# A change to a kernel

A Trainium2 kernel in raw Bass. Each change is traced through the code before it is run; then its result is given, and at the end why.

## The inputs

From the reference program:

~~~python
kernel_name = 'mk_xattn_ffn_d1_seqx_r8_11b690'
~~~

The reference program's inputs, by name, type and shape:

~~~text
x: float32 [64, 128, 128]
ctx_1024: float32 [64, 77, 128]
L0_xattn_Wk: float32 [128, 128]
L0_xattn_Wv: float32 [128, 128]
L0_xattn_bv: float32 [128]
L0_xattn_Wq: float32 [128, 128]
L0_xattn_bq: float32 [128]
L0_xattn_Wo: float32 [128, 128]
L0_xattn_bo: float32 [128]
L0_ffn_w1s: float32 [128, 512]
L0_ffn_w2s: float32 [128, 512]
L0_ffn_w3s: float32 [512, 128]
L0_ffn_W1: float32 [8, 128, 512]
L0_ffn_W2: float32 [8, 128, 512]
L0_ffn_W3: float32 [8, 512, 128]
L0_ffn_Wg: float32 [128, 8]
~~~

## The kernel

This version passes the check below. Parts that the changes do not touch are left out, as marked.

~~~python
from collections import namedtuple
from contextlib import ExitStack
import numpy as np
import concourse.bass as bass
from concourse import mybir
F32 = mybir.dt.float32
F32R = mybir.dt.float32r
BF16 = mybir.dt.bfloat16
I32 = mybir.dt.int32
ALU = mybir.AluOpType
ACT = mybir.ActivationFunctionType
AX = mybir.AxisListType
P = 128
B, K, D = 64, 77, 128
G = 4
NG = B // G
E, F = 8, 512
NK = F // P
TOK = B * P
R = 2 * P
# ... lines 21 to 23 left out
ROW = 2 * D + 1
PAD_TILES = TOK // R + 1
LIST_TILES = E * PAD_TILES + 1
RING = 8
PERIOD = 4
ENTRIES = PERIOD * SINGLES
STAGES = 4
LATE = 4
# ... lines 32 to 36 left out
UP_BANKS = ((0, 4), (2, 3))
T_BANKS = (7, 1)
LAST_BANKS = (1, 5, 6, 7)
NOWHERE = 4 * TOK
QUOTA = (0,) * 2 + (4,) * 10 + (3,) * 4
HALVES = (2,) * 4 + (1,) * 8 + (0,) * 4
Step = namedtuple("Step", "n lap slot")
def step(h, off, ring):
    lap, slot = divmod(off, ring)
    return Step(h * ring + off, h + lap, slot)
def is_single(t):
    return t.slot % PERIOD == PERIOD - 1 or isinstance(t.n, int) and t.n == TILES - 1
def entry(t):
    return ENTRIES - 1 if isinstance(t.n, int) and t.n == TILES - 1 else t.n
def landed(slot, laps):
    return (16 if slot % PERIOD == PERIOD - 1 else 32) * laps
def later_than(s, k):
    return not isinstance(s.n, int) or s.n >= k
def chunks(i):
    first = sum(QUOTA[:i])
    return range(first, first + QUOTA[i])
def halves(i):
    first = sum(HALVES[:i])
# ... lines 60 to 62 left out
def xattn_moe(nc, x, ctx_t, keys_in, values_in, w1s, w2s, w3s, W1, W2, W3, out):
# ... lines 64 to 67 left out
    with ExitStack() as stack:
# ... lines 69 to 72 left out
        bank = [stack.enter_context(nc.psum_tensor(f"bank{i}", [P, 512], F32)) for i in range(6)]
# ... lines 74 to 76 left out
        w3 = sb("w3", [P, (E + 1) * NK * D])
# ... lines 78 to 83 left out
        xh = [sb(f"xh{i}", [P, R], F32R) for i in range(2)]
        xl = [sb(f"xl{i}", [P, R], F32R) for i in range(2)]
# ... lines 86 to 96 left out
        ident = identwg[:, 0:P]
# ... lines 98 to 100 left out
        pad_i = sb("pad_i", [1, E], I32)
# ... lines 102 to 117 left out
        te = sb("te", [1, ENTRIES], I32)
        to = sb("to", [1, ENTRIES], I32)
        with ExitStack() as early:
            def eb(name, shape, dt=F32):
                return early.enter_context(nc.sbuf_tensor(name, shape, dt))
            raw = [eb(f"raw{i}", [P, F]) for i in range(2)]
# ... lines 124 to 158 left out
            stage = [eb(f"stage{i}", [P, G * ROW]) for i in range(STAGES)]
        w12_t = [sb(f"w12_t{i}", [P, 4 * F], F32R) for i in range(2)]
        ws_raw = sg[1][:, 0:2 * F]
# ... lines 162 to 164 left out
        def pair_entries(table):
            return table[:, :].rearrange("p (c s) -> p c s", s=PERIOD)[:, 0:PAIRS // (PERIOD - 1), 0:PERIOD - 1]
        def single_entries(table):
            return table[:, :].rearrange("p (c s) -> p c s", s=PERIOD)[:, :, PERIOD - 1]
        spent = res[:, :, :].rearrange("p b d -> p (b d)")
        w3_t = [spent[:, i * F:(i + 1) * F] for i in range(2)]
        row_in = [spent[:, 2 * F + i * 2 * ROW:2 * F + (i + 1) * 2 * ROW].rearrange("p (j c) -> p j c", j=2)
                  for i in range(RING)]
        y_part = spent[:, 0:LATE * G * D]
        out_at = 2 * F + RING * 2 * ROW
        pair_out = [t[:, i * R:(i + 1) * R] for t in row_buf for i in range(2)]
        single_out = [spent[:, out_at + i * D:out_at + (i + 1) * D] for i in range(RING // PERIOD)]
        row_out = [single_out[i // PERIOD] if i % PERIOD == PERIOD - 1 else pair_out[i - i // PERIOD]
                   for i in range(RING)]
        ge = sge
        gg = [sg[1][:, i * NK * R:(i + 1) * NK * R] for i in range(2)]
# ... lines 181 to 184 left out
        names = """keys_loaded values_loaded wshared_loaded w3_loaded w3s_loaded
# ... lines 186 to 191 left out
        n2_ready n2T_ps hi_ready lo_ready gate_ps up_ps gelu_done inner_ready down_ps acc_ready
        id_staged zero_acc lists_full pads_ready tiles_ready padded
        xT_ps x_hi x_ready s_turn_ps w12_copied w3_copied r_up_ps r_gelu r_inner r_down_ps r_out
        y_read y_based last_down last_out y_stored
        act_passed dve_passed pool_passed""".split()
        S = {n: sem(n) for n in names}
        T = namedtuple("Sems", names)(**S)
# ... lines 199 to 201 left out
        listed = [sem(f"listed{i}") for i in range(STAGES)]
        tile_loaded = [sem(f"tile_loaded{i}") for i in range(RING)]
        scattered = [sem(f"scattered{i}") for i in range(RING)]
# ... lines 205 to 207 left out
            return slice(g * G, (g + 1) * G)
        def pair(g, q):
            return res[:, g * G + 2 * q:g * G + 2 * q + 2, :].rearrange("p b d -> p d b")
        def staged(g):
            return stage[g % STAGES][:, :].rearrange("p (g c) -> p g c", g=G)
        def laps(g, ring):
            return g // ring + 1
        def score_bank(g):
            return bank[1] if g == 1 else bank[4]
        def tile(h, off):
            return step(h, off, RING)
        def t_ahead(t, k):
            lap, slot = divmod(t.slot + k, RING)
# ... lines 221 to 226 stand in the diff
            return SINGLES - 1 if t.slot % PERIOD != PERIOD - 1 else t.lap * (RING // PERIOD) + t.slot // PERIOD
        first = RING + 2
        loops = (TILES - 2 - first) // RING
        def run_routed(eng, slot):
            for s in range(-1, first):
                slot(step(0, s, RING), s)
            with eng.Fori(0, loops) as h:
                for u in range(RING):
                    slot(tile(h, first + u), None)
            for s in range(first + loops * RING, TILES):
                slot(tile(0, s), s)
        def carry(eng, passed):
            eng.sem_inc(passed, 1)
        block = stack.enter_context(nc.Block())
        @block.sync
        def _(sp):
            def load_x(g):
                if g >= 2:
                    sp.wait_ge(T.stats1, g - 1)
                sp.dma_start(res[:, group(g), :], x_v[:, group(g), :]).then_inc(x_loaded[g % 2], 16)
            def load_ctx(g):
                if g >= 2:
                    sp.wait_ge(T.v_ps, g - 1)
                sp.dma_start(cxT[g % 2][:, :], ctx_t[:, g * G * K:(g + 1) * G * K]).then_inc(cx_loaded[g % 2], 16)
            def load_half(n):
                if n >= 2:
                    sp.wait_ge(T.half_split, n - 1)
                src = (W1, W2)[n % 2]
                sp.dma_start(raw[n % 2][:, :], src[n // 2, :, :]).then_inc(raw_loaded[n % 2], 16)
# ... lines 256 to 259 left out
            for dst, src in ((0, w1s), (1, w2s)):
                sp.dma_start(ws_raw[:, dst * F:(dst + 1) * F], src).then_inc(T.wshared_loaded, 16)
            sp.dma_start(w3[:, E * NK * D:].rearrange("p (s d) -> p s d", d=D),
# ... lines 263 to 265 left out
                load_half(n)
            for i in range(NG):
                if i + 2 < NG:
                    if i >= 1:
                        load_x(i + 2)
                    load_ctx(i + 2)
                for n in halves(i):
                    if n >= 2:
                        load_half(n)
            sp.dma_start(w3[:, 0:E * NK * D].rearrange("p (s d) -> p s d", d=D),
                         W3.rearrange("e (k p) d -> p (e k) d", p=P)).then_inc(T.w3_loaded, 16)
            def pad(row):
                sp.dma_start(rows[bass.ds(row, P), :], padding[:, :]).then_inc(T.padded, 16)
# ... lines 279 to 292 stand in the diff
                    sp.dma_start(row_in[t.slot][:, 0, :], rows[bass.ds(row, P), :]).then_inc(tile_loaded[t.slot], 16)
# ... lines 294 to 302 stand in the diff
            for k in range(TILES // RING * RING, TILES):
                load_tile(tile(0, k))
            for r in range(RING):
                sp.wait_ge(scattered[r], landed(r, TILES // RING) + (16 if r == (TILES - 1) % RING else 0))
            cut = (LATE - 1) * G * D
            first, last = slice((NG - LATE) * G, (NG - 1) * G), slice((NG - 1) * G, NG * G)
            sp.dma_start(y_part[:, cut:].rearrange("p (b d) -> p b d", d=D), out_v[:, last, :]).then_inc(T.y_read, 16)
            sp.wait_ge(T.y_read, 16)
            sp.dma_start(y_part[:, 0:cut].rearrange("p (b d) -> p b d", d=D), out_v[:, first, :]).then_inc(T.y_read, 16)
            sp.wait_ge(T.y_based, 2)
            sp.dma_start(out_v[:, first, :], y_part[:, 0:cut].rearrange("p (b d) -> p b d", d=D)
                         ).then_inc(T.y_stored, 16)
            def store(j, n):
                at = cut + j * D
                sp.wait_ge(T.last_out, j + n)
                sp.dma_start(out_v[:, (NG - 1) * G + j:(NG - 1) * G + j + n, :],
# ... lines 319 to 321 left out
            sp.wait_ge(T.y_stored, 4 * 16)
        @block.gpsimd
        def _(pool):
            def const(ins):
                ins.then_inc(T.pool_consts, 1)
            const(nc.gpsimd.memset(ident, 0.0))
# ... lines 328 to 331 left out
            for g in range(G):
                const(nc.gpsimd.iota(start_b[:, g, :], [[PAD_TILES * R // P, E]], base=0, channel_multiplier=0,
# ... lines 334 to 337 left out
            nc.gpsimd.affine_select(out=ident, in_=ident, compare_op=ALU.not_equal, fill=1.0, base=0,
                                    pattern=[[-1, P]], channel_multiplier=1).then_inc(T.consts, 1)
            def rstd1(g):
                pool.wait_ge(T.stats1, g + 1)
                nc.gpsimd.tensor_scalar(ve1[g % 2][:, :], st1[g % 2][:, :, 2], 1.0 / D, EPS, ALU.mult, ALU.add
# ... lines 343 to 347 left out
                nc.gpsimd.tensor_tensor(nt1[g % 2][:, :], st1[g % 2][:, :, 1], rs1[g % 2][:, :], ALU.mult
                                        ).then_inc(T.nt1_ready, 1)
                nc.gpsimd.tensor_tensor(std1[g % 4][:, :], ve1[g % 2][:, :], rs1[g % 2][:, :], ALU.mult
                                        ).then_inc(T.std1_ready, 1)
                pool.wait_ge(T.nt1_ready, g + 1)
                nc.gpsimd.tensor_scalar(nb1[g % 2][:, :], nt1[g % 2][:, :], -1.0, 1.0, ALU.mult, ALU.add
                                        ).then_inc(T.nb1_ready, 1)
            def norm1(g):
# ... lines 356 to 358 left out
                for j in range(G):
                    last = nc.gpsimd.tensor_scalar(b4(xn[g % 2][:, :])[:, j, :], res[:, g * G + j, :],
                                                   rs1[g % 2][:, j:j + 1], nb1[g % 2][:, j:j + 1], ALU.mult, ALU.add)
# ... lines 362 to 373 left out
            const(nc.gpsimd.iota(start_e[:, :], [[PAD_TILES * R, E]], base=0, channel_multiplier=0,
# ... lines 375 to 380 left out
            def split(n):
                base = n // 2 * 4 * F + n % 2 * 2 * F
                hi = w12[:, base:base + F]
                pool.wait_ge(raw_loaded[n % 2], 16 * laps(n, 2))
                nc.gpsimd.tensor_copy(hi, raw[n % 2][:, :]).then_inc(T.half_hi, 1)
                pool.wait_ge(T.half_hi, n + 1)
                nc.gpsimd.tensor_tensor(w12[:, base + F:base + 2 * F], raw[n % 2][:, :], hi.bitcast(F32), ALU.subtract
                                        ).then_inc(T.half_split, 1)
            def rstd2(g):
                pool.wait_ge(T.stats2, g + 1)
                nc.gpsimd.tensor_scalar(ve2[g % 2][:, :], st2[g % 2][:, :, 2], 1.0 / D, EPS, ALU.mult, ALU.add
# ... lines 392 to 395 left out
            def number_rows(g):
                if g >= STAGES:
                    pool.wait_ge(listed[g % STAGES], G * 16 * laps(g - STAGES, STAGES))
# ... lines 399 to 402 left out
            def to_lists(g):
# ... lines 404 to 406 left out
                else:
                    pool.wait_ge(T.acc_ready, g + 1)
                pool.wait_ge(T.pos_ready, g + 1)
                pool.wait_ge(T.n2_ready, g + 1)
                for j in range(G):
                    nc.gpsimd.indirect_dma_start(
                        rows, bass.IndirectOffsetOnAxis(ap=pos[g % 4][:, j:j + 1], axis=0),
                        stage[g % STAGES][:, j * ROW:(j + 1) * ROW], None, bounds_check=E * PAD_TILES * R - 1,
                        oob_is_err=False).then_inc(listed[g % STAGES], 16)
# ... lines 416 to 442 left out
            def slot(t, s):
                if t_has(s, 0):
                    for j in range(1 if is_single(t) else 2):
                        pool.wait_ge(T.r_out, 2 * t.n + j + 1)
                        carry(pool, T.pool_passed)
                        nc.gpsimd.indirect_dma_start(
                            out_rows, bass.IndirectOffsetOnAxis(ap=row_in[t.slot][:, j, 2 * D:ROW].bitcast(I32), axis=0),
                            row_out[t.slot][:, j * D:(j + 1) * D], None, bounds_check=TOK - 1, oob_is_err=False
                        ).then_inc(scattered[t.slot], 16)
            run_routed(pool, slot)
        @block.scalar
        def _(act):
# ... lines 455 to 484 left out
            def gelu(n):
                act.wait_ge(T.gate_ps, n + 1)
                if n >= 2:
                    act.wait_ge(T.inner_ready, n - 1)
                nc.scalar.activation(sge[n % 2][:, :], bank[2][:, :], ACT.Gelu).then_inc(T.gelu_done, 1)
# ... lines 490 to 522 left out
            for i in range(2, NG):
# ... lines 524 to 526 left out
                for n in chunks(i)[0:2]:
                    gelu(n)
                evac_values(i)
                for n in chunks(i)[2:3]:
                    gelu(n)
# ... lines 532 to 535 left out
                for n in chunks(i)[3:]:
                    gelu(n)
            for n in range(NK * (NG - 3), NK * (NG - 2)):
                gelu(n)
            evac_hi(NG - 1)
            for k in range(2):
                gelu(NK * (NG - 2) + k)
            def copy_w12(t, w, e):
                if w == 0 and later_than(t, 2):
                    act.wait_ge(T.r_up_ps, 2 * (t.n - 1))
                    carry(act, T.act_passed)
                nc.scalar.copy(w12_t[t.slot % 2][:, w * 2 * F:(w + 1) * 2 * F],
                               w12[:, bass.ds(e * (4 * F) + w * 2 * F, 2 * F)].bitcast(F32)
                               ).then_inc(T.w12_copied, 1)
            def r_gelu(t, half):
                act.wait_ge(T.r_up_ps, 2 * t.n + half + 1)
                if later_than(t, 1):
                    act.wait_ge(T.r_inner, 2 * t.n - 1 + half)
                nc.scalar.activation(ge[half][:, :], bank[UP_BANKS[half][0]][:, :], ACT.Gelu
                                     ).then_inc(T.r_gelu, 2 if is_single(t) else 1)
# ... lines 556 to 580 stand in the diff
            for k in range(NK):
                gelu(NK * (NG - 1) + k)
            act.wait_ge(T.last_out, 3)
            at = ((LATE - 1) * G + 2) * D
            act.dma_start(out_v[:, (NG - 1) * G + 2, :], y_part[:, at:at + D]).then_inc(T.y_stored, 16)
        @block.vector
        def _(dve):
            def stats1(g):
                dve.wait_ge(x_loaded[g % 2], 16 * laps(g, 2))
                if g >= 2:
                    dve.wait_ge(T.nt1_ready, g - 1)
                for q in range(2):
                    last = nc.vector.bn_stats(st1[g % 2][:, 2 * q:2 * q + 2, :].rearrange("p b c -> p (b c)"), pair(g, q))
                last.then_inc(T.stats1, 1)
            def residual(g):
                dve.wait_ge(T.att_ps, g + 1)
                dve.wait_ge(T.rsum_ready, g + 1)
                for j in range(G):
                    at = j // 2 * 512 + j % 2 * VC
                    last = nc.vector.scalar_tensor_tensor(res[:, g * G + j, :], xy[:, at:at + D], rsm[g % 2][:, j:j + 1],
                                                          res[:, g * G + j, :], ALU.mult, ALU.add)
                last.then_inc(T.res_ready, 1)
            def att_logits(g):
                dve.wait_ge(T.lgx_ready, g + 1)
                sums = pr[:, :].rearrange("p (g c) -> p g c", g=G)[:, :, K:SC]
                nc.vector.tensor_tensor(lgw[:, :, :], lgx[g % 2][:, :, :], sums.to_broadcast([P, G, E]), ALU.mult
# ... lines 607 to 610 left out
                nc.vector.tensor_tensor(lg[:, :, :].rearrange("p (h j) e -> p h j e", h=2),
                                        lgw[:, :, :].rearrange("p (h j) e -> p h j e", h=2), at_x, ALU.add
# ... lines 613 to 624 left out
            def choose(g):
# ... lines 626 to 629 left out
                nc.vector.tensor_tensor(is_best[:, :, :], is_best[:, :, :],
                                        weight[:, :].unsqueeze(1).to_broadcast([P, G, E]), ALU.mult
# ... lines 632 to 640 left out
            def norm2(g):
                dve.wait_ge(T.rstd2, g + 1)
                if g >= STAGES:
                    dve.wait_ge(listed[g % STAGES], G * 16 * laps(g - STAGES, STAGES))
                for j in range(G):
                    last = nc.vector.tensor_scalar(staged(g)[:, j, D:2 * D], res[:, g * G + j, :], st2[g % 2][:, j, 1:2],
                                                   rs2[g % 2][:, j:j + 1], ALU.subtract, ALU.mult)
                last.then_inc(T.n2_ready, 1)
            def maxima(g):
# ... lines 650 to 653 left out
                nc.vector.tensor_tensor(lgx[g % 2][:, :, :], sc[:, :, K:KC],
                                        std1[g % 4][:, :].unsqueeze(2).to_broadcast([P, G, E]), ALU.mult
# ... lines 656 to 660 left out
            def positions(g):
                dve.wait_ge(T.ranks_ps, g + 1)
                nc.vector.tensor_tensor(at_row[:, :, :], bank[5][:, 0:G * E].rearrange("p (g e) -> p g e", g=G),
                                        oh[g % 2][:, :, :], ALU.mult).then_inc(T.ranks_read, 1)
                dve.wait_ge(T.ranks_read, g + 1)
                nc.vector.tensor_reduce(pos_f[:, :], at_row[:, :, :], AX.X, ALU.add).then_inc(T.pos_summed, 1)
                dve.wait_ge(T.pos_summed, g + 1)
                nc.vector.tensor_copy(pos[g % 4][:, :], pos_f[:, :]).then_inc(T.pos_ready, 1)
            def low(g):
                dve.wait_ge(T.hi_ready, g + 1)
                nc.vector.tensor_tensor(slo[g % 2], bank[7], shi[g % 2].bitcast(F32), ALU.subtract
                                        ).then_inc(T.lo_ready, 1)
            def inner(n, slot=None):
                s, k = divmod(n, NK)
                dve.wait_ge(T.gelu_done, n + 1)
                dve.wait_ge(T.up_ps, n + 1)
                if k == 0 and 2 <= s < NG - 1:
                    dve.wait_ge(T.down_ps, s - 1)
                into = sg[s % 2 if slot is None else slot]
                nc.vector.tensor_tensor(into[:, k * 512:(k + 1) * 512], sge[n % 2][:, :], bank[3][:, :], ALU.mult
                                        ).then_inc(T.inner_ready, 1)
            def accumulate(g):
                dve.wait_ge(T.down_ps, g + 1)
                into = res[:, group(g), :] if is_late(g) else staged(g)[:, :, 0:D]
                nc.vector.tensor_tensor(into, res[:, group(g), :], b4(bank[1][:, :]), ALU.add).then_inc(T.acc_ready, 1)
            stats1(0)
            dve.wait_ge(T.fold_k_ps, 1)
            nc.vector.tensor_reduce(qsum[:, :], bank[2][:, 0:P], AX.X, ALU.add).then_inc(T.qsum_ready, 1)
            dve.wait_ge(T.qsum_ready, 1)
            nc.vector.tensor_scalar(qcol[:, :], qsum[:, :], bank[2][:, P:P + 1], -1.0 / D, ALU.subtract, ALU.mult
                                    ).then_inc(T.qcol_ready, 1)
            dve.wait_ge(T.qcol_ready, 1)
            nc.vector.tensor_scalar(fold_k[:, :], bank[2][:, 0:P], qcol[:, :], SCALE, ALU.add, ALU.mult
# ... lines 694 to 704 left out
            for w in range(2):
                base = E * 4 * F + w * 2 * F
                nc.vector.tensor_copy(w12[:, base:base + F], ws_raw[:, w * F:(w + 1) * F]).then_inc(T.wsplit_hi, 1)
            reciprocals(0)
            dve.wait_ge(T.wsplit_hi, 2)
            for w in range(2):
                base = E * 4 * F + w * 2 * F
                nc.vector.tensor_tensor(w12[:, base + F:base + 2 * F], ws_raw[:, w * F:(w + 1) * F],
                                        w12[:, base:base + F].bitcast(F32), ALU.subtract).then_inc(T.wsplit_lo, 1)
# ... lines 714 to 722 left out
            positions(0)
            stats1(3)
            for i in range(2, NG):
                a, d = i - 1, i - 3
                for n in chunks(i)[0:1]:
                    inner(n)
# ... lines 729 to 732 left out
                for n in chunks(i)[1:2]:
                    inner(n)
# ... lines 735 to 737 left out
                for n in chunks(i)[2:3]:
                    inner(n)
                maxima(i)
                norm2(a)
                positions(a)
                reciprocals(i)
                low(a)
                if 0 <= d < NG - LATE:
                    accumulate(d)
                for n in chunks(i)[3:]:
                    inner(n)
            end = NG - 1
            inner(NK * (NG - 3))
            residual(end)
            stats2(end)
            att_logits(end)
# ... lines 754 to 761 stand in the diff
                ins.then_inc(T.choice, 1)
                dve.wait_ge(T.choice, links[0])
            dve.wait_ge(T.counted, NG)
            ranks = bank[5][0:1, 0:E]
            link(nc.vector.tensor_copy(pad_i[:, :], ranks))
            dve.sem_inc(T.pads_ready, 1)
            inner(NK * (NG - 3) + 2)
            link(nc.vector.tensor_tensor(cnt[:, :], ranks, start_e[0:1, :], ALU.subtract))
            link(nc.vector.tensor_scalar(cnt_i[:, :], cnt[:, :], float(P - 1), None, ALU.add))
            link(nc.vector.tensor_single_scalar(half_i[:, :], cnt_i[:, :], int(np.log2(P)), ALU.arith_shift_right))
            link(nc.vector.tensor_single_scalar(pair_i[:, :], cnt_i[:, :], int(np.log2(R)), ALU.arith_shift_right))
            link(nc.vector.tensor_copy(halves_f[:, :], half_i[:, :]))
            link(nc.vector.tensor_copy(pairs_f[:, :], pair_i[:, :]))
            accumulate(NG - 4)
            inner(NK * (NG - 3) + 3)
            low(end)
            first_e = ones_f[0:1, :].to_broadcast([1, E])
            link(nc.vector.tensor_tensor_scan(tend[:, :], first_e, pairs_f[:, :], 0.0, ALU.mult, ALU.add))
            link(nc.vector.tensor_scalar(spare[:, :], pairs_f[:, :], -1.0, float(PAD_TILES), ALU.mult, ALU.add))
            link(nc.vector.tensor_tensor(tcmp, iota_t[:, :].unsqueeze(2).to_broadcast([1, PAIRS, E]),
                                         tend[:, :].unsqueeze(1).to_broadcast([1, PAIRS, E]), ALU.is_ge))
            inner(NK * (NG - 2))
            link(nc.vector.tensor_tensor(tskip, tcmp, spare[:, :].unsqueeze(1).to_broadcast([1, PAIRS, E]), ALU.mult))
            link(nc.vector.tensor_reduce(to_f[:, :], tskip, AX.X, ALU.add))
            link(nc.vector.tensor_tensor(to_f[:, :], to_f[:, :], iota_t[:, :], ALU.add))
            rows_of = to_f[:, :].rearrange("p (c s) -> p c s", s=PERIOD - 1)
            link(nc.vector.tensor_scalar(pair_entries(to), rows_of, float(E * PAD_TILES), float(R), ALU.min, ALU.mult))
            link(nc.vector.tensor_reduce(te_f[:, :], tcmp, AX.X, ALU.add))
# ... lines 790 to 795 stand in the diff
            link(nc.vector.tensor_tensor_scan(left_end[:, :], first_e, left[:, :], 0.0, ALU.mult, ALU.add))
            link(nc.vector.tensor_tensor(left_step[:, :], taken_e[:, 1:E + 1], taken_e[:, 0:E], ALU.subtract))
# ... lines 798 to 804 stand in the diff
            link(nc.vector.tensor_tensor(sskip, scmp, left_step[:, :].unsqueeze(1).to_broadcast([1, SINGLES, E]),
                                         ALU.mult))
            so_f, se_f = to_f[:, 0:SINGLES], te_f[:, 0:SINGLES]
            link(nc.vector.tensor_reduce(so_f, sskip, AX.X, ALU.add))
            link(nc.vector.scalar_tensor_tensor(so_f, taken_e[:, 0:1].to_broadcast([1, SINGLES]), 2.0, so_f, ALU.mult,
                                                ALU.add))
            link(nc.vector.tensor_tensor(so_f, so_f, order, ALU.add))
            link(nc.vector.tensor_scalar(single_entries(to), so_f, float(2 * E * PAD_TILES), float(P), ALU.min, ALU.mult))
# ... lines 813 to 862 stand in the diff
                    s_turned(t)
                for half in range(2):
                    if t_has(s, 1):
                        if not is_single(t_ahead(t, 1)):
                            r_inner(t_ahead(t, 1), half)
                        elif half:
                            s_inner(t_ahead(t, 1))
                    if t_has(s, 0) and not is_single(t):
# ... lines 871 to 879 stand in the diff
            late = (NG - LATE) * G
            flat = res[:, late:NG * G, :].rearrange("p b d -> p (b d)")
            cut = (LATE - 1) * G * D
            dve.wait_ge(T.y_read, 16)
            nc.vector.tensor_tensor(y_part[:, cut:], y_part[:, cut:], flat[:, cut:], ALU.add).then_inc(T.y_based, 1)
            dve.wait_ge(T.y_read, 32)
            nc.vector.tensor_tensor(y_part[:, 0:cut], y_part[:, 0:cut], flat[:, 0:cut], ALU.add).then_inc(T.y_based, 1)
            dve.wait_ge(T.y_based, 2)
            for j in range(G):
                dve.wait_ge(T.last_down, j + 1)
                at = cut + j * D
                nc.vector.tensor_tensor(y_part[:, at:at + D], y_part[:, at:at + D], bank[LAST_BANKS[j]][:, 0:D],
                                        ALU.add).then_inc(T.last_out, 1)
        @block.tensor
        def _(pe):
            mm, tr = nc.tensor.matmul, nc.tensor.transpose
# ... lines 896 to 903 left out
            def transpose_in(g):
# ... lines 905 to 907 left out
                for j in range(G):
                    last = tr(bank[0][:, j * P:(j + 1) * P], b4(xn[g % 2][:, :])[:, j, :], ident)
                last.then_inc(T.xnT_ps, 1)
            def keys(g):
                pe.wait_ge(cx_loaded[g % 2], 16 * laps(g, 2))
# ... lines 913 to 942 left out
            def transpose_probs(g):
                pe.wait_ge(T.exp_done, g + 1)
                pe.wait_ge(T.lgx_ready, g + 1)
                for j in range(G):
                    last = tr(score_bank(g)[0:SC, j * P:(j + 1) * P], pr[:, j * SC:(j + 1) * SC], ident)
# ... lines 948 to 960 left out
            def transpose_n2(g):
# ... lines 962 to 964 left out
                for j in range(G):
                    last = tr(bank[7][:, j * P:(j + 1) * P], staged(g)[:, j, D:2 * D], ident)
                last.then_inc(T.n2T_ps, 1)
            def up(n):
                s, k = divmod(n, NK)
                if n == 0:
                    pe.wait_ge(T.v_sb, 2)
                    pe.wait_ge(T.wsplit_lo, 2)
                    pe.wait_ge(T.w3s_loaded, 16)
                if k == 0:
                    pe.wait_ge(T.lo_ready, s + 1)
                for w, done in ((0, T.gate_ps), (1, T.up_ps)):
                    if n >= 1:
                        pe.wait_ge((T.gelu_done, T.inner_ready)[w], n)
                    base = E * 4 * F + w * 2 * F + k * P
                    hi, lo = w12[:, base:base + P], w12[:, base + F:base + F + P]
                    dst = bank[2 + w][:, :]
                    mm(dst, hi, shi[s % 2], start=True, stop=False)
                    mm(dst, hi, slo[s % 2], start=False, stop=False)
                    mm(dst, lo, shi[s % 2], start=False, stop=True).then_inc(done, 1)
            def down(g, half):
                if half == 0:
                    pe.wait_ge(T.inner_ready, NK * (g + 1))
                    if g >= 1:
                        pe.wait_ge(T.acc_ready, g)
                for j in range(2 * half, 2 * half + 2):
                    for k in range(NK):
                        last = mm(bank[1][:, j * D:(j + 1) * D], sg[g % 2][:, k * 512 + j * P:k * 512 + (j + 1) * P],
                                  w3[:, (E * NK + k) * D:(E * NK + k + 1) * D], start=k == 0, stop=k == NK - 1)
                if half:
                    last.then_inc(T.down_ps, 1)
            def count(first, batches, lhsT, rhs):
                return mm(bank[5][:, first * E:(first + batches) * E], lhsT, rhs,
# ... lines 998 to 1006 left out
            def finish_count(g):
                pe.wait_ge(T.ranks_read, g + 1)
                all_oh = oh[g % 2][:, :, :].rearrange("p g e -> p (g e)")
                last = count(0, G, rest[:, :], all_oh)
                for j in range(1, G):
                    last = count(0, j, ones_b[:, :], oh[g % 2][:, j:j + 1, :].to_broadcast([P, j, E]))
                last.then_inc(T.counted, 1)
# ... lines 1014 to 1038 left out
            finish_count(0)
            transpose_in(2)
            keys(2)
            for i in range(2, NG):
                a, d = i - 1, i - 3
                down_now = 0 <= d < NG - LATE
                for n in chunks(i)[0:1]:
                    up(n)
                attend(a)
                for n in chunks(i)[1:2]:
                    up(n)
                values(i)
                for n in chunks(i)[2:3]:
                    up(n)
                rank(a)
                scores(i)
                for n in chunks(i)[3:]:
                    up(n)
                if down_now:
                    down(d, 0)
                transpose_n2(a)
                transpose_probs(i)
                if down_now:
                    down(d, 1)
                finish_count(a)
                if i + 1 < NG:
                    transpose_in(i + 1)
                    keys(i + 1)
            end = NG - 1
            up(NK * (NG - 3))
            attend(end)
# ... lines 1070 to 1090 stand in the diff
                if half == 0:
                    pe.wait_ge(T.w12_copied, 2 * (t.n + 1))
                if later_than(t, 1):
                    pe.wait_ge(T.r_inner, 2 * t.n - 1 + (half and not after_single(t)))
                for w in range(2):
                    for k in (2 * half, 2 * half + 1):
                        base = w * 2 * F + k * P
                        hi, lo = w12_t[q][:, base:base + P], w12_t[q][:, base + F:base + F + P]
                        dst = bank[UP_BANKS[half][w]][:, k % 2 * R:(k % 2 + 1) * R]
                        mm(dst, hi, xh[q][:, :], start=True, stop=False)
                        mm(dst, hi, xl[q][:, :], start=False, stop=False)
                        last = mm(dst, lo, xh[q][:, :], start=False, stop=True)
                last.then_inc(T.r_up_ps, 1)
            def s_up(t, w):
                q = t.slot % 2
                if w == 0:
                    pe.wait_ge(T.w12_copied, 2 * (t.n + 1))
                    pe.wait_ge(T.r_inner, 2 * t.n - 1)
                base = w * 2 * F
                hi, lo = w12_t[q][:, base:base + F], w12_t[q][:, base + F:base + 2 * F]
                dst = bank[UP_BANKS[0][w]][:, :]
                mm(dst, xh[q][:, 0:P], hi, start=True, stop=False)
                mm(dst, xh[q][:, 0:P], lo, start=False, stop=False)
                mm(dst, xl[q][:, 0:P], hi, start=False, stop=True).then_inc(T.r_up_ps, 1)
            def s_turn(t):
                pe.wait_ge(T.r_inner, 2 * t.n + 1)
                pe.wait_ge(T.r_out, 2 * t.n)
                for k in range(NK):
                    last = tr(bank[6][:, k * P:(k + 1) * P], gg[t.slot % 2][:, F + k * P:F + (k + 1) * P], ident)
                last.then_inc(T.s_turn_ps, 1)
            def r_down(t, j):
                wide = P if is_single(t) else R
                if j == 0:
                    pe.wait_ge(T.r_inner, 2 * (t.n + 1))
                    pe.wait_ge(T.w3_copied, t.n + 1)
                if later_than(t, 1):
                    pe.wait_ge(T.r_out, 2 * t.n - 1 + j)
                for k in range(NK):
                    last = mm(bank[5 + j][:, 0:D], gg[t.slot % 2][:, k * wide + j * P:k * wide + (j + 1) * P],
                              w3_t[t.slot % 2][:, k * D:(k + 1) * D], start=k == 0, stop=k == NK - 1)
# ... lines 1131 to 1142 stand in the diff
                    pe.wait_ge(T.x_ready, t.n + 2)
                for half in range(2):
                    if t_has(s, 1):
                        (s_up if is_single(t_ahead(t, 1)) else r_up)(t_ahead(t, 1), half)
                    if t_has(s, 0):
                        if not is_single(t):
                            r_down(t, half)
                        elif half:
# ... lines 1151 to 1160 stand in the diff
            pe.wait_ge(T.inner_ready, NK * NG - 1)
            pe.wait_ge(T.r_out, 2 * TILES)
            for j in range(G):
                for k in range(NK - 1):
                    mm(bank[LAST_BANKS[j]][:, 0:D], sg[0][:, k * 512 + j * P:k * 512 + (j + 1) * P],
                       w3[:, (E * NK + k) * D:(E * NK + k + 1) * D], start=k == 0, stop=False)
            pe.wait_ge(T.inner_ready, NK * NG)
            k = NK - 1
            for j in range(G):
                mm(bank[LAST_BANKS[j]][:, 0:D], sg[0][:, k * 512 + j * P:k * 512 + (j + 1) * P],
                   w3[:, (E * NK + k) * D:(E * NK + k + 1) * D], start=False, stop=True).then_inc(T.last_down, 1)
_INS = ['x', 'ctx_t', 'keys_in', 'values_in', 'L0_ffn_w1s', 'L0_ffn_w2s', 'L0_ffn_w3s', 'L0_ffn_W1', 'L0_ffn_W2', 'L0_ffn_W3']
def kernel(**inputs):
# ... lines 1174 to 1194 left out
~~~

## The check

Each version is built for the chip and then run in the instruction-level simulator with its race detector on. The run must end, and the outputs must be finite and agree with the reference within bounds. A version can fail by a data race, a semaphore race, a deadlock, NaN or inf, wrong values, a read of memory that it has not written, or a refusal by the build. The simulator fills memory that was never written with NaN and refuses most reads of bytes that still belong to an earlier tile. The race detector takes semaphore waits and drains, with what follows from them, as order. Queue order serves between TensorE's matmuls and transposes, except in the row-tile case below; on another engine it does not order a compute instruction's write after an earlier compute instruction's read, whatever the distance. It also counts as data races, when nothing orders them, two engines on one PSUM bank and 32-partition quadrant, reads included; two matmuls from different row tiles of one tiling mode into one bank and quadrant; and two Pool instructions in which different Q7 cores both read or both write the same 16 partitions, the cores being counted from each operand's start partition. A wait on an engine's compute instruction covers its earlier compute instructions. Most reads of SBUF or PSUM bytes last written under another tensor's name are refused, padding included.

## Change 1, to the kernel above

~~~diff
--- before.py
+++ after.py
@@ -221,6 +221,10 @@
             return Step(t.n + k, t.lap + lap, slot)
         def t_has(s, k):
             return s is None or 0 <= s + k < TILES
+        def turned(t):
+            if isinstance(t.n, int) and t.n == 1:
+                return bank[6]
+            return bank[T_BANKS[t.slot % 2]]
         def after_single(t):
             return t.slot % PERIOD == 0
         def single_no(t):
@@ -279,14 +283,14 @@
             for j in range(2):
                 pad(E * PAD_TILES * R + j * P)
             sp.wait_ge(T.pads_ready, 1)
-            for e in range(E):
-                pad(sp.value_load(pad_i[0:1, e:e + 1], min_val=0, max_val=(LIST_TILES - 1) * R))
-            def load_tile(t, first=False):
-                row = sp.value_load(to[0:1, bass.ds(entry(t), 1)], min_val=0, max_val=(LIST_TILES - 1) * R)
-                if first:
-                    sp.wait_ge(T.padded, (E + 2) * 16)
-                    for r in range(STAGES):
-                        sp.wait_ge(listed[r], G * 16 * (NG // STAGES))
+            def rows_at(table):
+                return nc.values_load_multi_w_load_instructions(table, engines=[mybir.EngineType.SP], min_val=0,
+                                                                max_val=(LIST_TILES - 1) * R)[1]
+            for row in rows_at(pad_i[0:1, :]):
+                pad(row)
+            def load_tile(t, row=None):
+                if row is None:
+                    row = sp.value_load(to[0:1, bass.ds(entry(t), 1)], min_val=0, max_val=(LIST_TILES - 1) * R)
                 if later_than(t, RING):
                     sp.wait_ge(scattered[t.slot], landed(t.slot, t.lap))
                 if is_single(t):
@@ -294,9 +298,16 @@
                 else:
                     sp.dma_start(row_in[t.slot], rows[bass.ds(row, R), :].rearrange("(j p) c -> p j c", j=2)
                                  ).then_inc(tile_loaded[t.slot], 16)
+            sp.wait_ge(T.tiles_ready, 1)
+            pairs_first = rows_at(to[0:1, 0:PERIOD - 1])
+            sp.wait_ge(T.padded, (E + 2) * 16)
+            for r in range(STAGES):
+                sp.wait_ge(listed[r], G * 16 * (NG // STAGES))
+            for k in range(PERIOD - 1):
+                load_tile(tile(0, k), pairs_first[k])
             sp.wait_ge(T.tiles_ready, 2)
-            for k in range(RING):
-                load_tile(tile(0, k), first=k == 0)
+            for k in range(PERIOD - 1, RING):
+                load_tile(tile(0, k))
             with sp.Fori(1, TILES // RING) as h:
                 for u in range(RING):
                     load_tile(tile(h, u))
@@ -556,25 +567,30 @@
             def load_expert(t):
                 return act.value_load(te[0:1, bass.ds(entry(t), 1)], min_val=0, max_val=E - 1)
             def slot(t, s):
-                if t_has(s, 2):
+                if t_has(s, 2) and s != -1:
+                    if s == 1:
+                        act.wait_ge(T.tiles_ready, 2)
                     f = t_ahead(t, 2)
                     e = load_expert(f)
                 for half in range(2):
-                    if t_has(s, 2):
+                    if t_has(s, 2) and s != -1:
                         copy_w12(f, half, e)
                     if t_has(s, 1) and not (half and is_single(t_ahead(t, 1))):
                         r_gelu(t_ahead(t, 1), half)
-            act.wait_ge(T.tiles_ready, 2)
+            act.wait_ge(T.tiles_ready, 1)
             act.wait_ge(T.half_split, NG)
             act.wait_ge(T.att_ps, NG)
             act.wait_ge(T.xy_read, NG)
             e = load_expert(tile(0, 0))
-            for w in range(2):
-                copy_w12(tile(0, 0), w, e)
-            for k in range(2, NK):
-                gelu(NK * (NG - 2) + k)
+            copy_w12(tile(0, 0), 0, e)
+            gelu(NK * (NG - 2) + 2)
+            copy_w12(tile(0, 0), 1, e)
+            gelu(NK * (NG - 2) + 3)
             for r in range(STAGES):
                 act.wait_ge(listed[r], G * 16 * (NG // STAGES))
+            e = load_expert(tile(0, 1))
+            for w in range(2):
+                copy_w12(tile(0, 1), w, e)
             act.wait_ge(T.inner_ready, NK * (NG - 1))
             run_routed(act, slot)
             act.wait_ge(T.r_inner, 2 * TILES)
@@ -754,8 +770,46 @@
             choose_best(end)
             choose(end)
             inner(NK * (NG - 3) + 1)
+            positions(end)
             norm2(end)
-            positions(end)
+            def copy_w3(t):
+                e = dve.value_load(te[0:1, bass.ds(entry(t), 1)], min_val=0, max_val=E - 1)
+                if later_than(t, 2):
+                    dve.wait_ge(T.r_down_ps, 2 * (t.n - 1))
+                    carry(dve, T.dve_passed)
+                nc.vector.tensor_copy(w3_t[t.slot % 2], w3[:, bass.ds(e * F, F)]).then_inc(T.w3_copied, 1)
+            def r_inner(t, half):
+                dve.wait_ge(T.r_gelu, 2 * t.n + half + 1)
+                if half == 0 and later_than(t, 2):
+                    dve.wait_ge(T.r_down_ps, 2 * (t.n - 1))
+                nc.vector.tensor_tensor(gg[t.slot % 2][:, half * F:(half + 1) * F], ge[half][:, :],
+                                        bank[UP_BANKS[half][1]][:, :], ALU.mult).then_inc(T.r_inner, 1)
+            def s_inner(t):
+                dve.wait_ge(T.r_gelu, 2 * t.n + 2)
+                dve.wait_ge(T.r_up_ps, 2 * t.n + 2)
+                if later_than(t, 2):
+                    dve.wait_ge(T.r_down_ps, 2 * (t.n - 1))
+                nc.vector.tensor_tensor(gg[t.slot % 2][:, F:2 * F], ge[0][:, :], bank[UP_BANKS[0][1]][:, :], ALU.mult
+                                        ).then_inc(T.r_inner, 1)
+            def s_turned(t):
+                dve.wait_ge(T.s_turn_ps, single_no(t) + 1)
+                nc.vector.tensor_copy(gg[t.slot % 2][:, 0:F], bank[6][:, :]).then_inc(T.r_inner, 1)
+            def r_out(t, j):
+                dve.wait_ge(T.r_down_ps, 2 * t.n + j + 1)
+                if j == 0 and later_than(t, RING):
+                    dve.wait_ge(scattered[t.slot], landed(t.slot, t.lap))
+                nc.vector.tensor_tensor(row_out[t.slot][:, j * D:(j + 1) * D], row_in[t.slot][:, j, 0:D],
+                                        bank[5 + j][:, 0:D], ALU.add).then_inc(T.r_out, 2 if is_single(t) else 1)
+            def parts(t):
+                n = P if is_single(t) else R
+                dve.wait_ge(T.xT_ps, t.n + 1)
+                if later_than(t, 2):
+                    dve.wait_ge(T.r_up_ps, 2 * (t.n - 1))
+                src = turned(t)[:, 0:n]
+                nc.vector.tensor_copy(xh[t.slot % 2][:, 0:n], src).then_inc(T.x_hi, 1)
+                dve.wait_ge(T.x_hi, t.n + 1)
+                nc.vector.tensor_tensor(xl[t.slot % 2][:, 0:n], src, xh[t.slot % 2][:, 0:n].bitcast(F32), ALU.subtract
+                                        ).then_inc(T.x_ready, 1)
             links = [4 * NG]
             def link(ins):
                 links[0] += 1
@@ -790,6 +844,7 @@
             experts_of = te_f[:, :].rearrange("p (c s) -> p c s", s=PERIOD - 1)
             link(nc.vector.tensor_scalar(pair_entries(te), experts_of, float(E - 1), None, ALU.min))
             dve.sem_inc(T.tiles_ready, 1)
+            inner(NK * (NG - 2) + 1)
             link(nc.vector.tensor_scalar(taken[:, 1:E + 1], tend[:, :], float(PAIRS), None, ALU.min))
             link(nc.vector.tensor_tensor(taken_e[:, 0:E], taken[:, 1:E + 1], taken[:, 0:E], ALU.subtract))
             link(nc.vector.scalar_tensor_tensor(left[:, :], taken_e[:, 0:E], -2.0, halves_f[:, :], ALU.mult, ALU.add))
@@ -798,7 +853,11 @@
             link(nc.vector.scalar_tensor_tensor(left_step[:, :], left_step[:, :], 2.0, left[:, :], ALU.mult,
                                                 ALU.subtract))
             link(nc.vector.tensor_scalar(left_step[:, :], left_step[:, :], float(2 * PAD_TILES), None, ALU.add))
-            inner(NK * (NG - 2) + 1)
+            inner(NK * (NG - 2) + 2)
+            accumulate(NG - 3)
+            inner(NK * (NG - 2) + 3)
+            dve.wait_ge(T.w3_loaded, 16)
+            parts(tile(0, 0))
             order = iota_t[:, 0:SINGLES]
             link(nc.vector.tensor_tensor(scmp, order.unsqueeze(2).to_broadcast([1, SINGLES, E]),
                                          left_end[:, :].unsqueeze(1).to_broadcast([1, SINGLES, E]), ALU.is_ge))
@@ -813,50 +872,11 @@
             link(nc.vector.tensor_reduce(se_f, scmp, AX.X, ALU.add))
             link(nc.vector.tensor_scalar(single_entries(te), se_f, float(E - 1), None, ALU.min))
             dve.sem_inc(T.tiles_ready, 1)
-            accumulate(NG - 3)
-            inner(NK * (NG - 2) + 2)
-            inner(NK * (NG - 2) + 3)
-            def copy_w3(t):
-                e = dve.value_load(te[0:1, bass.ds(entry(t), 1)], min_val=0, max_val=E - 1)
-                if later_than(t, 2):
-                    dve.wait_ge(T.r_down_ps, 2 * (t.n - 1))
-                    carry(dve, T.dve_passed)
-                nc.vector.tensor_copy(w3_t[t.slot % 2], w3[:, bass.ds(e * F, F)]).then_inc(T.w3_copied, 1)
-            def r_inner(t, half):
-                dve.wait_ge(T.r_gelu, 2 * t.n + half + 1)
-                if half == 0 and later_than(t, 2):
-                    dve.wait_ge(T.r_down_ps, 2 * (t.n - 1))
-                nc.vector.tensor_tensor(gg[t.slot % 2][:, half * F:(half + 1) * F], ge[half][:, :],
-                                        bank[UP_BANKS[half][1]][:, :], ALU.mult).then_inc(T.r_inner, 1)
-            def s_inner(t):
-                dve.wait_ge(T.r_gelu, 2 * t.n + 2)
-                dve.wait_ge(T.r_up_ps, 2 * t.n + 2)
-                if later_than(t, 2):
-                    dve.wait_ge(T.r_down_ps, 2 * (t.n - 1))
-                nc.vector.tensor_tensor(gg[t.slot % 2][:, F:2 * F], ge[0][:, :], bank[UP_BANKS[0][1]][:, :], ALU.mult
-                                        ).then_inc(T.r_inner, 1)
-            def s_turned(t):
-                dve.wait_ge(T.s_turn_ps, single_no(t) + 1)
-                nc.vector.tensor_copy(gg[t.slot % 2][:, 0:F], bank[6][:, :]).then_inc(T.r_inner, 1)
-            def r_out(t, j):
-                dve.wait_ge(T.r_down_ps, 2 * t.n + j + 1)
-                if j == 0 and later_than(t, RING):
-                    dve.wait_ge(scattered[t.slot], landed(t.slot, t.lap))
-                nc.vector.tensor_tensor(row_out[t.slot][:, j * D:(j + 1) * D], row_in[t.slot][:, j, 0:D],
-                                        bank[5 + j][:, 0:D], ALU.add).then_inc(T.r_out, 2 if is_single(t) else 1)
-            def parts(t):
-                n = P if is_single(t) else R
-                dve.wait_ge(T.xT_ps, t.n + 1)
-                if later_than(t, 2):
-                    dve.wait_ge(T.r_up_ps, 2 * (t.n - 1))
-                src = bank[T_BANKS[t.slot % 2]][:, 0:n]
-                nc.vector.tensor_copy(xh[t.slot % 2][:, 0:n], src).then_inc(T.x_hi, 1)
-                dve.wait_ge(T.x_hi, t.n + 1)
-                nc.vector.tensor_tensor(xl[t.slot % 2][:, 0:n], src, xh[t.slot % 2][:, 0:n].bitcast(F32), ALU.subtract
-                                        ).then_inc(T.x_ready, 1)
             def slot(t, s):
                 if t_has(s, 2):
                     parts(t_ahead(t, 2))
+                if s == -1:
+                    accumulate(NG - 2)
                 if t_has(s, 1):
                     copy_w3(t_ahead(t, 1))
                 if t_has(s, 0) and is_single(t):
@@ -871,9 +891,6 @@
                         r_out(t, half)
                 if t_has(s, 0) and is_single(t):
                     r_out(t, 0)
-            dve.wait_ge(T.w3_loaded, 16)
-            parts(tile(0, 0))
-            accumulate(NG - 2)
             run_routed(dve, slot)
             for k in range(NK):
                 inner(NK * end + k, slot=0)
@@ -1070,21 +1087,21 @@
             down(NG - 4, 0)
             up(NK * (NG - 3) + 1)
             rank(end)
+            up(NK * (NG - 3) + 2)
+            finish_count(end)
             down(NG - 4, 1)
-            finish_count(end)
-            up(NK * (NG - 3) + 2)
             up(NK * (NG - 3) + 3)
             transpose_n2(end)
             up(NK * (NG - 2))
             down(NG - 3, 0)
             up(NK * (NG - 2) + 1)
+            up(NK * (NG - 2) + 2)
             down(NG - 3, 1)
-            up(NK * (NG - 2) + 2)
             up(NK * (NG - 2) + 3)
             def fetch_T(t):
                 pe.wait_ge(tile_loaded[t.slot], 16 * (t.lap + 1))
                 for j in range(1 if is_single(t) else 2):
-                    last = tr(bank[T_BANKS[t.slot % 2]][:, j * P:(j + 1) * P], row_in[t.slot][:, j, D:2 * D], ident)
+                    last = tr(turned(t)[:, j * P:(j + 1) * P], row_in[t.slot][:, j, D:2 * D], ident)
                 last.then_inc(T.xT_ps, 1)
             def r_up(t, half):
                 q = t.slot % 2
@@ -1131,12 +1148,15 @@
                 last.then_inc(T.r_down_ps, 2 if is_single(t) else 1)
             def slot(t, s):
                 if s == -1:
+                    down(NG - 2, 0)
+                    fetch_T(t_ahead(t, 2))
                     pe.wait_ge(T.x_ready, 1)
                     r_up(t_ahead(t, 1), 0)
-                    pe.wait_ge(T.acc_ready, NG - 1)
-                    fetch_T(t_ahead(t, 2))
+                    down(NG - 2, 1)
                     r_up(t_ahead(t, 1), 1)
                     return
+                if s == 1:
+                    pe.wait_ge(T.acc_ready, NG - 1)
                 if t_has(s, 2):
                     fetch_T(t_ahead(t, 2))
                 if t_has(s, 1):
@@ -1151,10 +1171,8 @@
                             r_down(t, 0)
                         else:
                             s_turn(t)
-            down(NG - 2, 0)
             pe.wait_ge(T.lo_ready, NG)
             fetch_T(tile(0, 0))
-            down(NG - 2, 1)
             run_routed(pe, slot)
             for k in range(NK):
                 up(NK * end + k)
~~~

### Trace

1. The hunks, in order.
 - `turned(t)` sends tile 1's transposes to `bank[6]`; other tiles keep `T_BANKS`.
 - SP: pad rows are read together. Tiles 0-2 load after `tiles_ready` 1, tiles 3-7 after 2.
 - ACT: starts at `tiles_ready` 1. Tile 0's two copies are interleaved with gelu 58 and 59, tile 1's copies move ahead of `run_routed`, and slot -1 copies nothing.
 - DVE: `positions(end)` moves before `norm2(end)`. The routed helpers move up, inner 57-59, `accumulate(13)` and `parts(tile 0)` go between the table links, and `accumulate(14)` goes into slot -1.
 - PE: ups 54 and 58 and `finish_count` change places with the `down` halves. `down(14, ...)` moves into slot -1, and the `acc_ready` 15 wait moves to slot 1.

2. Does tile 1 in bank 6 meet another user? Slot -1 is Step(-1, -1, 7). `t_ahead(t, 2)` is divmod(9, 8) = (1, 1), so n = 1 and the bank is 6. Before it, `down(14, 0)` waits for `inner_ready` 60. DVE's `residual(15)` reads `xy` before inner 53, so that read is covered. The next writer of bank 6 is `r_down(tile 0, 1)`, behind `r_inner` 2. DVE issues `parts(tile 1)` before both of tile 0's `r_inner`, and a wait on a DVE instruction covers its earlier ones. Closed by `pe.wait_ge(T.r_inner, 2 * (t.n + 1))`.

3. Bank 1: `down(14, 0)` needs `acc_ready` 14, given by `accumulate(13)`. The next transpose into bank 1 is tile 3, at slot 1, behind `pe.wait_ge(T.acc_ready, NG - 1)`. Tile 2 uses bank 7 in slot 0, after `x_ready` 1 in slot -1 covered the reads of `parts(tile 0)`. Ordered.

4. Can the new tail deadlock? PE does up 53, rank(15), up 54, then `finish_count`, which needs `ranks_read` 16. DVE does inner 53, then positions(15), so up 54 finds `inner_ready` 54. `counted` 16 releases pads and inner 54. `accumulate(12)` gets `down_ps` 13 from `down(12, 1)`, issued before up 55. Later, up 58 needs inner 57, which now follows `tiles_ready` 1. `down(13, 1)` follows up 58 and feeds `accumulate(13)`, and up 59 needs `inner_ready` 59. ACT's gelu 58 itself waits for `gate_ps` 59 and `inner_ready` 57. No cycle.

5. `parts(tile 0)` now precedes `tiles_ready` 2. It needs `xT_ps` 1, so tile 0 must be loaded, and SP loads tiles 0-2 at `tiles_ready` 1. In slot -1, PE issues tile 1's transpose and then `down(14, 1)`. DVE does `parts(tile 1)` and then `accumulate(14)` at `down_ps` 15. Both sequences progress.

6. Table reads during later table writes: SP reads `to[0:1, 0:3]`, and ACT reads `te` entries 0, 1 and 2. `single_entries` writes indices 3, 7, and so on. The pair entries are complete at `tiles_ready` 1. Tile 3 is the first single, and ACT waits for 2 at slot 1. Disjoint. The placement of `scmp` and the other temporaries is in left-out lines and supports no finding.

7. `w12_copied` reaches 2 after tile 0 and 4 after tile 1. Tile 2 waits for `r_up_ps` 2 before overwriting `w12_t[0]`. Tile 1's copies come after all the `listed` waits. Which of the left-out `early` buffers this buffer overlaps cannot be read from the printed lines. Values of `e` are used only under the condition that assigns them.

8. Does bringing `positions(end)` forward lose a wait? `positions(15)` waits for `ranks_ps` 16, `ranks_read` 16 and `pos_summed` 16, then writes `pos[g % 4][:, :]`, which is `pos[3]`. The previous user of `pos[3]` is group 11: `to_lists(11)` gives `pos[g % 4][:, j:j + 1]` as the offsets of four indirect DMAs, which increment `listed[3]`. `positions` itself waits on no `listed`.

9. Where was this write-after-read ordered? In the loop, DVE issues `norm2(a)` and then `positions(a)`. For g >= 4, `norm2` waits `dve.wait_ge(listed[g % STAGES], G * 16 * laps(g - STAGES, STAGES))`. At g = 15 that is `listed[3]` >= 64 * 3 = 192, the landing of groups 3, 7 and 11. For a middle trip, norm2(8) waits for `listed[0]` >= 128 and then positions(8) writes `pos[0]`, last used by group 4. The old tail had the same order for group 15. The new tail writes `pos[3]` first and waits for 192 only afterwards.

10. Could another chain cover it? norm2(14) waited for `listed[2]` at 192, which concerns group 10 and another semaphore. `ranks_ps` 16 comes from PE's `rank(15)`, fed by DVE's one-hot choice. Pool's `number_rows(15)` waits for `listed[3]` at 192, but the visible DVE consumer of Pool's group-15 second-norm work is `norm2(15)`, through `rstd2`, and that is now later. PE's `down(12, 0)` proves `acc_ready` 12, which merely permits `to_lists(11)` to start. Inner 52 and 53 wait for PE and ACT results. Pool's loop order and parts of `choose` are left out; no printed line gives DVE the group-11 completion before `positions(15)`.

11. Could the DMA issue alone suffice? DVE would still need a signal from Pool issued after `to_lists(11)`, and none is printed. The Trainium skill's DMA page says completion is known from the full semaphore increment, and here that is 192 on `listed[3]`. Distance in time gives the detector no order. This suspicion stays open as a fault.

12. Same swap, the other direction: does `norm2(15)` still protect `stage[3]`? Its own wait stays inside it, and `to_lists(15)` waits for both `pos_ready` and `n2_ready`. Only `pos[3]` lost its protection.

13. Weighing: the banks, the tail's waits and the early table reads hold on the printed lines. The expected first failure is DVE's `tensor_copy` into `pos[3]` in `positions(15)`, unordered with group 11's indirect DMAs reading their offsets there. If a left-out Pool or `choose` line supplied the order, the version would probably pass, with bank 6 as its riskiest access, closed by the `r_inner` 2 wait. The forecast is a data race.

Verdict before the run: it fails with a data race (chance of passing: 20 in 100).

### Result

The version failed with a data race.

~~~text
RaceCondition: Single-core race (core 0)
WRITE(pos3) without proper synchronization with prior op READ(pos3) that updates listed3 to 144, but this WRITE only waited on listed3 >= 128.
Prior Instruction I-1204 :  PL DMACopy out=[dt.float32@token_rows_set:[[257, 67840], [1, 257]]] in=[dt.float32@stage3_set:[[1028, 128], [1, 257]], dt.int32@pos3_set:[[4, 128], [1, 1]], R[Pool_val_67583_1202]] queue=qPoolDynamic mode=Copy oob_is_err=False cce_op=AluOpType.bypass single_packet=False ant_dge_precooked=False  update:S[listed3]+=16
Current Instruction I-4013 : DVE TensorCopy wait:S[pos_summed]>=16 out=[dt.int32@pos3_set:[[4, 128], [1, 4]]] in=[dt.float32@pos_f_set:[[4, 128], [1, 4]]]  update:S[pos_ready]++1
~~~

## Trying a fix

Step 9 found it: 144 on listed3 is group 11's first DMA, and 128 is DVE's last wait, from norm2(11). The WRITE(pos3) in positions(15) needs 192 first, so a wait before the moved call supplies it and keeps the new order.

~~~diff
--- before.py
+++ after.py
@@ -771,4 +771,5 @@
             choose(end)
             inner(NK * (NG - 3) + 1)
+            dve.wait_ge(listed[end % STAGES], G * 16 * laps(end - STAGES, STAGES))
             positions(end)
             norm2(end)
~~~

The wait for 192 orders all four offset reads of group 11 before the write of pos3. Group 15's increments need pos_ready 16 and come after it. Group 11's lists need only acc_ready 12, pos_ready 12 and n2_ready 12, so no deadlock is expected. The remaining risk is a hidden overlap: w12_t is now filled before the table links end, and the homes of their temporaries are left out. Chance of passing: 73 in 100.

The patched version passed the check.

The pass confirms that the wait for 192 closes the race and shows no second fault; the patched version was not run on a chip. The order is needed, and the new call order stays; `positions(15)` now starts only once group 11's DMAs have landed. "need only acc_ready 12, pos_ready 12 and n2_ready 12" guesses at left-out lines: parts of `to_lists` and Pool's order are not printed.

## Why change 1 failed

The check's rule decides: this write must be ordered after the earlier read by waits or drains, or by what follows from them. Until the change, the wait inside `norm2(end)` also protected the call after it. The Trainium skill's overview calls unsynchronised engine access to the same memory a real hazard, and its DMA page makes the full increment the completion. Whether the offsets could still be unread on a chip four groups later turns on left-out Pool order, so harm is unclear and not run.

The trace in hindsight. The forecast was right, by the real cause. Steps 8 and 9 decided it, and their arithmetic holds: `laps(11, 4)` is 3 and 64 * 3 = 192. Step 10 rested partly on left-out Pool and `choose` lines; the message settles that doubt, and step 11's, since it shows that no other wait covered the reads. Steps 6 and 7 left temporaries and buffer overlap open; the patched version keeps those placements and passed the simulator. No second fault was named.

To carry over. When two calls on one engine are swapped, list the waits inside the one that used to come first and check whether the other's reads or writes relied on them, especially writes to ring buffers that indirect DMAs read as offsets.
